# A change to a kernel

A Trainium2 kernel in raw Bass. Each change is traced through the code before it is run; then its result is given, and at the end why.

## The inputs

From the reference program:

~~~python
kernel_name = 'mk_xattn_ffn_d2_seqx_r8_2a8dde'
~~~

The reference program's inputs, by name, type and shape:

~~~text
x: float32 [2, 512, 128]
ctx_1024: float32 [2, 154, 128]
mask_BxS2_bk0: bool [2, 154]
L0_xattn_Wq: float32 [128, 128]
L0_xattn_bq: float32 [128]
L0_xattn_Wk: float32 [128, 128]
L0_xattn_bk: float32 [128]
L0_xattn_Wv: float32 [128, 128]
L0_xattn_bv: float32 [128]
L0_xattn_Wo: float32 [128, 128]
L0_xattn_bo: float32 [128]
L0_xattn_gamma: float32 [128]
L0_xattn_beta: float32 [128]
L0_ffn_wf: float32 [128, 128]
L0_ffn_uf: float32 [128, 128]
L0_ffn_bf: float32 [128]
L0_ffn_wi: float32 [128, 128]
L0_ffn_ui: float32 [128, 128]
L0_ffn_bi: float32 [128]
L0_ffn_wc: float32 [128, 128]
L0_ffn_uc: float32 [128, 128]
L0_ffn_bc: float32 [128]
L0_ffn_wo: float32 [128, 128]
L0_ffn_uo: float32 [128, 128]
L0_ffn_bo: float32 [128]
L0_ffn_in_c: float32 [128]
L1_xattn_Wq: float32 [128, 128]
L1_xattn_bq: float32 [128]
L1_xattn_Wkv: float32 [128, 256]
L1_xattn_bkv: float32 [256]
L1_xattn_Wo: float32 [128, 128]
L1_xattn_bo: float32 [128]
L1_ffn_Wg: float32 [128, 8]
L1_ffn_bg: float32 [8]
L1_ffn_W1: float32 [8, 128, 256]
L1_ffn_b1: float32 [8, 256]
L1_ffn_W2: float32 [8, 256, 128]
L1_ffn_b2: float32 [8, 128]
~~~

## The kernel

This version passes the check below. Parts that the changes do not touch are left out, as marked.

~~~python
from contextlib import ExitStack
import concourse.bass as bass
from concourse import mybir
P = 128
NB = 2
NJ = 4
T = NJ * P
TK = 154
KB = 32
TKP = P + KB
KR = TK - P
H = 16
HD = P // H
HG = 4
HQ = H // HG
GW = 32
E = 8
HC = 2
EPS_LN = 1e-5
EPS_DEN = 1e-6
MASKED = -1.75 * 2.0 ** 127
QK_SCALE = float(HD) ** -0.5
QB = HG * HD
ROW_ONE = 3 * QB
ROWS_SCORE = ROW_ONE + 1
NMW = 4 * HG
ROWS_ALL = ROW_ONE + NMW
SEL_K = ((0, ROW_ONE), (2 * QB, ROW_ONE))
SEL_Q = ((4 * QB, ROWS_SCORE), (5 * QB, ROWS_SCORE))
SEL_ON = (0, 1, 4, 6)
SEL_W = 8 * QB + 1
F32 = mybir.dt.float32
F32R = mybir.dt.float32r
BF16 = mybir.dt.bfloat16
U8 = mybir.dt.uint8
U32 = mybir.dt.uint32
ALU = mybir.AluOpType
ACT = mybir.ActivationFunctionType
AX = mybir.AxisListType
W_FFN = ("wf", "wi", "wc", "uf", "ui", "uc", "wo", "uo")
C_BQ0, C_BF, C_BI, C_BC, C_INC, C_BOF, C_BK1, C_BQ1, C_B1 = 0, 1, 2, 3, 4, 5, 6, 7, 8
N_COLS = C_B1 + E * HC
R_BO0, R_GAMMA, R_BETA, R_BO1, R_BG = 0, P, 2 * P, 3 * P, 4 * P
R_BK0, R_BV0, R_BV1 = R_BG + E, R_BG + E + P, R_BG + E + 2 * P
N_ROWS = R_BV1 + P
LN_X, LN_R, LN_X1, LN_X2, LN_X3 = range(5)
N_LN = 5
NJ_DVE = 2
T_NORM0, T_NORM1, T_NORM2, T_NORM3, T_TURN, T_PROJ, T_IN, T_GATE, T_PICK, T_COMB, T_NEXT = range(11)
UNIT_PE = {1: (0, T_NORM0), 3: (0, T_NORM1), 4: (0, T_NORM2), 5: (0, T_NORM3), 7: (0, T_TURN), 9: (0, T_PROJ),
           11: (1, T_NORM0), 13: (0, T_IN), 15: (0, T_GATE), 17: (0, T_COMB), 18: (1, T_NORM1), 21: (1, T_NORM2)}
UNIT_ACT = {8: (0, T_PROJ), 13: (0, T_IN), 15: (0, T_GATE), 18: (0, T_COMB)}
UNIT_DVE = {1: (0, T_NORM0), 3: (0, T_NORM1), 4: (0, T_NORM2), 5: (0, T_NORM3), 9: (0, T_PROJ), 11: (1, T_NORM0),
            12: (0, T_IN), 15: (0, T_GATE), 16: (0, T_PICK), 18: (1, T_NORM1), 21: (1, T_NORM2)}
TAIL_PE = {(0, 1): T_TURN, (0, 3): T_PROJ, (3, 0): T_IN, (3, 2): T_GATE, (5, 2): T_COMB}
TAIL_ACT = {(0, 1): T_PROJ, (2, 2): T_NEXT, (3, 0): T_IN, (4, 0): T_GATE, (5, 2): T_COMB}
TAIL_DVE = {(0, 3): T_PROJ, (2, 2): T_IN, (3, 3): T_GATE, (4, 2): T_PICK}
LN_X3_UNIT = 10
LAG = 4
def two_blocks(nc, x, ctxt, mask, w_ctx, w_l0, w_ffn, w_l1, cols, rows, w1, w2, b2, out):
    with ExitStack() as ctx:
        def sb(name, shape, dt=F32):
            return ctx.enter_context(nc.sbuf_tensor(name, shape, dt))
        bank = [ctx.enter_context(nc.psum_tensor(f"bank{i}", [P, 512], F32)) for i in range(8)]
        def sem(name):
            return ctx.enter_context(nc.semaphore(name))
        x_t = sb("x_t", [P, NB, NJ, P])
        ctx_t = sb("ctx_t", [P, NB, TKP])
        ctx_rep = sb("ctx_rep", [P, NB, HG, KB])
        mask_u = sb("mask_u", [1, NB, TKP], U8)
        wc_s = sb("wc_s", [P, 4 * P])
        w0_s = sb("w0_s", [P, 2 * P])
        wf_s = sb("wf_s", [P, 8 * P])
        w3_s = sb("w3_s", [P, 2 * P + E])
        col = sb("col", [P, N_COLS])
        row = sb("row", [P, N_ROWS])
        w1_s = sb("w1_s", [P, E, HC * P])
        w2_s = sb("w2_s", [P, E, HC, P])
        w1_h = sb("w1_h", [P, E, HC * P], F32R)
        w1_l = sb("w1_l", [P, E, HC * P], F32R)
        w2_h = sb("w2_h", [P, E, HC, P], F32R)
        w2_l = sb("w2_l", [P, E, HC, P], F32R)
        b1_t = sb("b1_t", [E * HC, P])
        b2_s = sb("b2_s", [3 * E, P])
        b2_r = sb("b2_r", [3 * E, P])
# ... lines 86 to 116 left out
        a_n = sb("a_n", [P, NB, NJ, P])
        y_t = sb("y_t", [P, NB, NJ, P])
        x_beta = sb("x_beta", [P, NB, NJ, P])
        a_f = sb("a_f", [P, NB, T])
        q_m = sb("q_m", [P, NB, T])
        q_e = sb("q_e", [P, NB, T])
        q0 = sb("q0", [P, NB, T])
        den = q_e
        rden = q_m
        r_t = sb("r_t", [P, NB, NJ, P])
        x1 = sb("x1", [P, NB, NJ, P])
        z_n = a_n
        z_f = q0
        NPR = 2 * (HG + 1)
        prob = sb("prob", [P, NPR, T])
        g_act = prob[:, 0:NB * 3].rearrange("p (b g) t -> p b g t", b=NB)
        g_f = q_m
        g_i = q_e
        u_f = g_act[:, :, 0]
        cell = y_t[:].rearrange("p b j d -> p b (j d)")
        uo_half = sb("uo_half", [P, P])
        h_f = cell
        x2 = x_t
        x2_bo = x_beta
        s_n = a_n
        s_f = a_f
        q1 = q_m
        q_r1 = q_e
        NH = 2 * HC
        NEC = 3
        pair = sb("pair", [P, 2 * (NH + NEC), T], F32R)
        hid_h, hid_l = pair[:, 0:NH], pair[:, NH:2 * NH]
        ec_h, ec_l = pair[:, 2 * NH:2 * NH + NEC], pair[:, 2 * NH + NEC:]
        keys = pair[:, 0:12].rearrange("p (b n) t -> p b (n t)", b=NB)
        kz = keys[:, :, 0:H * TKP].rearrange("p b (q g k) -> p b q g k", q=HQ, g=HG)
        kz_t = keys[:, :, H * TKP:H * TKP + HQ * P].rearrange("p b (q g k) -> p b q g k", q=HQ, g=HG)
        w1_first = prob[:, NB * 3:].rearrange("p n t -> p (n t)").rearrange("p (e h) -> p e h", e=E)
        q_s = sb("q_s", [P, NB, HQ, T], F32R)
        q_late = sb("q_late", [P, 2, T], F32R)
        q_hl = (pair[:, 12:14], q_late)
        sel = sb("sel", [P, HQ, SEL_W], F32R)
        k_hl = q_late[:, :, 0:NB * TKP]
        k_flat = q_s[:, 1].rearrange("p q t -> p (q t)")[:, 0:NB * HQ * TKP]
        k_f = k_flat.rearrange("p (q b k) -> p b q k", q=HQ, b=NB)
        v1 = k0_m
        v_a = sb("v_a", [P, NB, H, GW])
        v_b = sb("v_b", [P, NB, HQ, HG * GW])
        nmax = sb("nmax", [P, NB, HQ, NJ, HG])
        nm_r1 = sb("nm_r1", [P, NB, HQ, NJ, HG])
        nm_part = sb("nm_part", [P, NB, HQ, NJ, NMW], BF16)
        o_ev = ((q_m[:, 0], q_m[:, 1], q_e[:, 0], q_e[:, 1]), (a_f[:, 0], a_f[:, 1], cell[:, 0], cell[:, 1]))
        rsum = sb("rsum", [P, NB, HQ, NJ * HG])
        o_t = z_n
        o_f = z_f
        x3 = r_t
        e_n = z_n
        e_f = z_f
        ec = early
        logit = sb("logit", [P, NB, NJ, E])
        top_v = sb("top_v", [P, NB, NJ, E])
        top_i = sb("top_i", [P, NB, NJ, E], U32)
        top_f = sb("top_f", [P, NB, NJ, E])
        gap = sb("gap", [P, NB, NJ])
        gap_e = sb("gap_e", [P, NB, NJ])
# ... lines 181 to 288 left out
        st_mm = sem("st_mm")
        prob_ready = sem("prob_ready")
        pv_mm = sem("pv_mm")
        o_ev_ready = sem("o_ev_ready")
        o_normed = sem("o_normed")
        o_turned = sem("o_turned")
        o_ready = sem("o_ready")
        o_tr = sem("o_tr")
        o_f_ready = sem("o_f_ready")
        att1_mm = sem("att1_mm")
        x2_bo_ready = sem("x2_bo_ready")
# ... lines 300 to 307 left out
        logit_mm = sem("logit_mm")
        gap_ready = sem("gap_ready")
        top_ready = sem("top_ready")
        gap_exp = sem("gap_exp")
        comb_ready = sem("comb_ready")
        comb_tr = sem("comb_tr")
        comb_f_ready = sem("comb_f_ready")
        comb_b_mm = sem("comb_b_mm")
        ec_ready = sem("ec_ready")
        ec_hi = sem("ec_hi")
        ec_lo = sem("ec_lo")
        h1_mm = sem("h1_mm")
        hid_hi = sem("hid_hi")
        hid_lo = sem("hid_lo")
        y_mm = sem("y_mm")
        y_f_ready = sem("y_f_ready")
        y_tr = sem("y_tr")
        res_ready = sem("res_ready")
        stored = sem("stored")
        UPB = H + HQ
        UNITS = [(hq, i) for hq in range(HQ) for i in range(HG + 1)]
        UNITS_ALL = NB * UPB
        RING = (0, 1, 6, 7)
        ST = (0, 1, 6)
        PV = 4
        TB = (2, 3)
        XP = ((4, 5), (2, 3))
        K_BANK = (0, 2, 3)
        K_PAIRS = [range(3 * k, min(3 * k + 3, HQ * NB)) for k in range(3)]
        OUT = ((0, slice(0, NJ), XP[0][1]), (1, slice(0, NJ // 2), XP[1][1]), (1, slice(NJ // 2, NJ), XP[0][0]))
        NM = NB * HQ
        SPM = 2 * NJ
        ITEMS = [("turn", 0), ("proj", 0), ("turn", 1), ("proj", 1), ("query", 0), ("query", 1)]
        ITEMS += [("score", n) for n in range(SPM)] + [("query", 2), ("max", 0)]
        for m in range(1, NM):
            part = [("score", m * SPM + n) for n in range(SPM)]
            if m + 2 < NM:
                part.append(("query", m + 2))
            if m > 1:
                part.insert(4, ("max", m - 1))
            ITEMS += part
        ITEMS.append(("max", NM - 1))
        FIRST = 6
        ALONE = ITEMS.index(("max", 0)) + 6
        PER_UNIT = (3, 2, 2, 2, 2)
        def items_upto(u):
            a, i = divmod(u + 1, HG + 1)
            return min(len(ITEMS), ALONE + a * sum(PER_UNIT) + sum(PER_UNIT[:i]))
        def items_after(u):
            return range(items_upto(u - 1) if u >= 0 else 0, items_upto(u))
        for m in range(NM):
            assert ITEMS.index(("max", m)) < items_upto(m * (HG + 1) - 2 if m else -1)
        ITEM_BANK, BEFORE, LAST = [], [], {}
        for i in range(len(ITEMS)):
            ring = (2, 3, 5, 7) if i < items_upto(UPB - 1) else (5, 7)
            ITEM_BANK.append(ring[i % len(ring)])
            BEFORE.append(LAST.get(ITEM_BANK[i]))
            LAST[ITEM_BANK[i]] = i
        def item_bank(kind, m):
            return bank[ITEM_BANK[ITEMS.index((kind, m))]]
        def spread_bank(n):
            return XP[1][1] if n < 2 or n >= E else XP[0][1]
        def pv_done(u):
            return u // (HG + 1) * 2 + (2 if u % (HG + 1) == HG else 1)
        block = ctx.enter_context(nc.Block())
        @block.sync
        def _(sp):
            for b in range(NB):
                sp.dma_start(x_t[:, b], x[b].rearrange("(p j) d -> p j d", j=NJ)).then_inc(ld_x[b], 16)
            sp.wait_ge(ld_ctx, 32)
            sp.dma_start(row[:], rows.partition_broadcast(P)).then_inc(ld_row, 16)
            sp.dma_start(w0_s[:], w_l0).then_inc(ld_w0, 16)
            sp.dma_start(wf_s[:], w_ffn).then_inc(ld_wf, 16)
            sp.dma_start(w3_s[:], w_l1).then_inc(ld_w3, 16)
            for p in range(3):
                sp.dma_start(b2_s[p * E:(p + 1) * E], b2).then_inc(ld_b2, 16)
            sp.dma_start(w1_s[:], w1.rearrange("e d h -> d e h")).then_inc(ld_w1, 16)
            sp.dma_start(w1_first[:], w1[:, 0, :].partition_broadcast(P)).then_inc(ld_w1, 16)
            sp.dma_start(w2_s[:], w2.rearrange("e (c p) d -> p e c d", p=P)).then_inc(ld_w2, 16)
            sp.wait_ge(w1_based, 4)
            sp.wait_ge(b1_ready, 1)
            sp.dma_start(w1_s[0:1].rearrange("q e (c p) -> q (e c) p", c=HC), b1_t[:]).then_inc(ld_b1, 16)
            for k, (b, tiles, _) in enumerate(OUT):
                sp.wait_ge(res_ready, k + 1)
                sp.dma_start(out[b].rearrange("(p j) d -> p j d", j=NJ)[:, tiles], res[:, b, tiles]).then_inc(stored, 16)
            sp.wait_ge(stored, 16 * len(OUT))
        @block.gpsimd
        def _(pool):
            steps = [0]
            def link(ins):
                steps[0] += 1
                ins.then_inc(pool_step, 1)
                pool.wait_ge(pool_step, steps[0])
# ... lines 401 to 407 left out
            def rstd_of(n, b):
                k = n * NB + b
                pool.wait_ge(var_ready, k + 1)
                pool.tensor_tensor(rstd[:, n, b], vare[:, n, b], m_half[:], ALU.pow).then_inc(rstd_ready, 1)
                pool.wait_ge(rstd_ready, k + 1)
                pool.wait_ge(mean_ready, k + 1)
                pool.tensor_tensor(mean_rstd[:, n, b], neg_mean[:, n, b], rstd[:, n, b], ALU.mult)\
                    .then_inc(mean_rstd_ready, 1)
            def weight_lo(k):
                pool.wait_ge(w_hi, k + 1)
                w, h, lo = (w2_s, w2_h, w2_l) if k < 4 else (w1_s, w1_h, w1_l)
                s = slice(2 * (k % 4), 2 * (k % 4) + 2)
                pool.tensor_tensor(lo[:, s], w[:, s], h[:, s].bitcast(F32), ALU.subtract).then_inc(w_lo, 1)
            def add_rows(dst, src, off, b, done):
                v = row[:, off:off + P].rearrange("p (o d) -> p o d", o=1).broadcast_to([P, NJ, P])
                pool.tensor_tensor(dst[:, b], src[:, b], v, ALU.add).then_inc(done, 1)
# ... lines 424 to 485 left out
            def scaled_lo(n):
                pool.wait_ge(ec_hi, n + 1)
                pool.tensor_tensor(ec_l[:, n % NEC], ec[:, n % NEC], ec_h[:, n % NEC].bitcast(F32),
                                   ALU.subtract).then_inc(ec_lo, 1)
            def one_row(b):
                pool.wait_ge(logit_mm, b + 1)
                pool.memset(e_f[0:1, b], 1.0).then_inc(e_one, 1)
            rstd_of(LN_X3, 0)
            one_row(0)
            for n in range(NEC):
                scaled_lo(n)
            for n in range(NB * E - NEC):
                if n == 1:
                    rstd_of(LN_X3, 1)
                if n == E - NEC:
                    one_row(1)
                scaled_lo(n + NEC)
        @block.scalar
        def _(act):
# ... lines 505 to 508 left out
            def copy_out(src, dst, ready, n, done):
                act.wait_ge(ready, n)
                nc.scalar.activation(dst, src, ACT.Copy).then_inc(done, 1)
            def weight_hi(k):
                act.wait_ge(ld_w2 if k < 4 else ld_b1, 16)
                w, h = (w2_s, w2_h) if k < 4 else (w1_s, w1_h)
                s = slice(2 * (k % 4), 2 * (k % 4) + 2)
                nc.scalar.activation(h[:, s], w[:, s], ACT.Copy).then_inc(w_hi, 1)
            def values_out(b):
                act.wait_ge(v0_ready, b + 1)
                nc.scalar.activation(v1[:, b, 0], bank[b][:, 2 * P:3 * P], ACT.Copy)
                nc.scalar.activation(v1[:, b, 1], bank[2 + b][:, 2 * P:3 * P], ACT.Copy).then_inc(v1_ready, 1)
            def normalise(n, b, src, dst, ready, first=NJ_DVE):
                act.wait_ge(mean_rstd_ready, n * NB + b + 1)
                for j in range(first, NJ):
                    last = nc.scalar.activation(dst[:, b, j], src(b, j), ACT.Identity,
                                                bias=mean_rstd[:, n, b, j:j + 1], scale=rstd[:, n, b, j:j + 1])
                last.then_inc(ready, 1)
            def key_exp(b):
                act.wait_ge(k0_neg, b + 1)
                nc.scalar.activation(k0_e[:, b], k0_m[:, b], ACT.Exp).then_inc(k0_exp, 1)
            def query_exp(b):
                act.wait_ge(q0_mm, b + 1)
                if b == 0:
                    act.wait_ge(bq0_ready, 1)
                nc.scalar.activation(q_m[:, b], bank[6 + b][:], ACT.Relu, bias=bq0_neg[:], scale=-1.0)\
                  .then_inc(q0_neg, 1)
                act.wait_ge(q0_neg, b + 1)
                nc.scalar.activation(q_e[:, b], q_m[:, b], ACT.Exp, scale=-1.0).then_inc(q0_exp, 1)
            def denominator(b):
                act.wait_ge(kv0_ready, b + 1)
                act.wait_ge(q0_ready, b + 1)
                nc.scalar.activation(den[:, b], q0[:, b], ACT.Identity, bias=eps_den[:],
                                     scale=kv0[:, b, P:P + 1]).then_inc(den_ready, 1)
# ... lines 543 to 593 left out
            for step in range(NB):
                bias = gate0 if step == 0 else gate1
                for g in range(3):
                    if step == 0 and g == 2:
                        copy_out(bank[7][:], z_f[:, 1], z_tr, 2, z_f_ready)
                    act.wait_ge(gates_mm, 3 * step + g + 1)
                    nc.scalar.activation(g_act[:, step, g], bank[3 * step + g][:], ACT.Tanh,
                                         bias=bias[:, g:g + 1], scale=1.0 if g == 2 else 0.5).then_inc(gates_act, 1)
                if step == 0:
                    for k in range(8):
# ... lines 604 to 608 left out
            def turn_out(b):
                copy_out(item_bank("turn", b)[:], s_f[:, b], s_tr, b + 1, s_f_ready)
            def query_hi(b):
                act.wait_ge(q1_mm, b + 1)
                if b == 1:
                    act.wait_ge(k_mm, len(K_PAIRS))
                nc.scalar.activation(q_hl[b][:, 0], item_bank("proj", b)[:], ACT.Identity, bias=col[:, C_BQ1:C_BQ1 + 1],
                                     scale=1.0).then_inc(q_hi, 1)
            def query_out(m):
                b, q = divmod(m, HQ)
                act.wait_ge(q_mm, m + 1)
                if b == 1:
                    act.wait_ge(kz_ready, 2 * HG)
                nc.scalar.activation(q_s[0:ROWS_SCORE, b, q], item_bank("query", m)[0:ROWS_SCORE], ACT.Identity,
                                     bias=one_row[:], scale=1.0).then_inc(q_ready, 1)
            def max_out(m):
                b, q = divmod(m, HQ)
                src = item_bank("max", m)[ROW_ONE:ROWS_ALL, 0:T // 2].bitcast(BF16)
                copy_out(src, q_s[ROW_ONE:ROWS_ALL, b, q], nm_tr, m + 1, nm_f_ready)
            def item(i):
                kind, m = ITEMS[i]
                if kind == "turn":
                    turn_out(m)
                elif kind == "proj":
                    query_hi(m)
                elif kind == "query":
                    query_out(m)
                elif kind == "max":
                    max_out(m)
            def exps(u):
                act.wait_ge(st_mm, u + 1)
                if u >= NPR:
                    act.wait_ge(pv_mm, pv_done(u - NPR))
                nc.scalar.activation(prob[:, u % NPR], bank[ST[u % 3]][:], ACT.Exp).then_inc(prob_ready, 1)
            def group_out(m):
                b, hq = divmod(m, HQ)
                act.wait_ge(pv_mm, pv_done(b * UPB + hq * (HG + 1) + HG))
                nc.scalar.activation(o_ev[b][hq], bank[PV][:], ACT.Copy).then_inc(o_ev_ready, 1)
            def tail(b, piece):
                first = bank[TB[0]][:]
                if piece == T_PROJ:
                    copy_out(first, o_f[:, b], o_tr, b + 1, o_f_ready)
                elif piece == T_IN:
                    copy_out(first, e_f[:, b], e_tr, b + 1, e_f_ready)
                elif piece == T_NEXT:
                    normalise(LN_X3, b, lambda b, j: x3[:, b, j], e_n, e_ready_act)
                elif piece == T_GATE:
                    act.wait_ge(gap_ready, b + 1)
                    nc.scalar.activation(gap_e[:, b], gap[:, b], ACT.Exp).then_inc(gap_exp, 1)
                elif piece == T_COMB:
                    copy_out(bank[TB[0]][0:3 * E, 0:T // 2].bitcast(BF16), comb_f[:, b], comb_tr, b + 1,
                             comb_f_ready)
            def scaled_hi(n):
                act.wait_ge(ec_ready, n + 1)
                nc.scalar.activation(ec_h[:, n % NEC], ec[:, n % NEC], ACT.Copy).then_inc(ec_hi, 1)
            def hidden(n, c):
                g = n * HC + c
                act.wait_ge(h1_mm, g + 1)
                if g >= NH:
                    act.wait_ge(y_mm, (g - NH) // HC + 1)
                nc.scalar.activation(hid_h[:, g % NH], bank[RING[g % 4]][:], ACT.Relu).then_inc(hid_hi, 1)
            for b in range(NB):
                normalise(LN_X2, b, lambda b, j: x2[:, b, j], s_n, s_ready_act)
                if b == 0:
                    item(0)
            for i in range(1, FIRST):
                item(i)
            for u in range(-1, UNITS_ALL + LAG + 1):
                if 0 <= u < UNITS_ALL:
                    exps(u)
                if u < UNITS_ALL:
                    for i in items_after(u):
                        if i >= FIRST:
                            item(i)
                m, late = divmod(u - LAG - 1, HG + 1)
                if late == HG and m >= 0:
                    group_out(m)
                if u - UPB in UNIT_ACT:
                    tail(*UNIT_ACT[u - UPB])
                if u in (UNITS_ALL, UNITS_ALL + 2):
                    scaled_hi((u - UNITS_ALL) // 2)
            for c in range(HC):
                hidden(0, c)
            scaled_hi(2)
            for n in range(NB * E):
                for i in range(HC + 1):
                    if (n, i) in TAIL_ACT:
                        tail(1, TAIL_ACT[n, i])
                    if i < HC and n + 1 < NB * E:
                        hidden(n + 1, i)
                    elif i == HC and n + NEC < NB * E:
                        scaled_hi(n + NEC)
                if n == E:
                    copy_out(bank[XP[0][0]][:], y_f[:, 0], y_mm, E, y_f_ready)
            for k, (_, tiles, _) in enumerate(OUT[1:]):
                c = slice(tiles.start * P, tiles.stop * P)
                copy_out(bank[XP[1][0]][:, c], y_f[:, 1, c], y_mm, NB * E, y_f_ready)
        @block.tensor
        def _(pe):
            def transposes(dst, src, done):
                for j in range(NJ):
                    last = pe.transpose(dst[:, j * P:(j + 1) * P], src[:, j], ident[:])
                last.then_inc(done, 1)
            pe.wait_ge(ld_ctx, 32)
            pe.wait_ge(pad_ready, 1)
            for b in range(NB):
                pe.matmul(bank[b][:, 0:3 * P], ctx_t[:, b, 0:P], wc_s[:, 0:3 * P], start=True, stop=True)\
                  .then_inc(ctx_a_mm, 1)
                if b == 0:
                    pe.wait_ge(ctx_rep_ready, 1)
                pe.matmul(bank[2 + b][:, 0:3 * P], ctx_rep[:, b], wc_s[:, 0:3 * P], start=True, stop=True)\
                  .then_inc(ctx_b_mm, 1)
            pe.wait_ge(consts_ready, 3)
            for b in range(NB):
                pe.wait_ge(a_ready, b + 1)
# ... lines 724 to 741 left out
            def numerator(b):
                pe.wait_ge(kv0_ready, b + 1)
                pe.wait_ge(q0_ready, b + 1)
                pe.matmul(bank[6 + b][:], kv0[:, b, 0:P], q0[:, b], start=True, stop=True).then_inc(num_mm, 1)
            def project(b):
                pe.wait_ge(u_ready, b + 1)
                for j in range(NJ):
                    last = pe.matmul(bank[4 + b][:, j * P:(j + 1) * P], u_f[:, b, j * P:(j + 1) * P],
                                     w0_s[:, P:2 * P], start=True, stop=True)
                last.then_inc(att0_mm, 1)
            def select(out, windows, q, parts):
                for k, (at, n) in enumerate(windows):
                    mm = pe.matmul(out[0:n], sel[:, q, at:at + n], parts[:, k], start=k == 0, stop=k == 1)
                return mm
            numerator(0)
            pe.wait_ge(v1_ready, NB)
# ... lines 758 to 807 left out
            def turn_in(b):
                pe.wait_ge(s_ready, b + 1)
                pe.wait_ge(s_ready_act, b + 1)
                transposes(item_bank("turn", b), s_n[:, b], s_tr)
            def project_q(b):
                pe.wait_ge(s_f_ready, b + 1)
                pe.matmul(item_bank("proj", b)[:], w3_s[:, 0:P], s_f[:, b], start=True, stop=True).then_inc(q1_mm, 1)
            def query(m):
                b, q = divmod(m, HQ)
                pe.wait_ge(q_lo, b + 1)
                select(item_bank("query", m)[:], SEL_Q, q, q_hl[b]).then_inc(q_mm, 1)
            def scores(n):
                m, i = divmod(n, SPM)
                b, q = divmod(m, HQ)
                j, g = i // 2, i % 2 * 2
                if i == 0:
                    pe.wait_ge(q_ready, m + 1)
                if n == 0:
                    pe.wait_ge(kz_ready, 2 * HG)
                pe.matmul(item_bank("score", n)[:, 0:2 * TK].rearrange("p (g k) -> p g k", k=TK),
                          q_s[0:ROWS_SCORE, b, q, j * P:(j + 1) * P], kz[0:ROWS_SCORE, b, q, g:g + 2, 0:TK],
                          start=True, stop=True).then_inc(score_mm, 1)
            def max_turn(m):
                b, q = divmod(m, HQ)
                pe.wait_ge(nm_parts, m + 1)
                to = item_bank("max", m)[ROW_ONE:ROWS_ALL, 0:T // 2].bitcast(BF16)
                for j in range(NJ):
                    last = pe.transpose(to[:, j * P:(j + 1) * P], nm_part[:, b, q, j], ident_b[:])
                last.then_inc(nm_tr, 1)
            def wait_item(i):
                kind, m = ITEMS[i]
                pe.wait_ge({"turn": s_f_ready, "proj": q_lo, "query": q_ready, "score": max_taken,
                            "max": nm_f_ready}[kind], m + 1)
            def item(i):
                if BEFORE[i] is not None:
                    wait_item(BEFORE[i])
                kind, m = ITEMS[i]
                {"turn": turn_in, "proj": project_q, "query": query, "score": scores, "max": max_turn}[kind](m)
            def st(u):
                b, n = divmod(u, UPB)
                hq, i = UNITS[n]
                pe.wait_ge(nm_f_ready, b * HQ + hq + 1)
                if u >= 3:
                    pe.wait_ge(prob_ready, u - 2)
                stack = kz[0:ROWS_ALL, b, hq, i, 0:P] if i < HG else kz_t[0:ROWS_ALL, b, hq].rearrange("p g k -> p (g k)")
                pe.matmul(bank[ST[u % 3]][:], stack, q_s[0:ROWS_ALL, b, hq], start=True, stop=True).then_inc(st_mm, 1)
            def pv(u):
                b, n = divmod(u, UPB)
                hq, i = UNITS[n]
                m = b * HQ + hq
                o = bank[PV]
                if i < HG - 1:
                    return
                pe.wait_ge(prob_ready, u + 1)
                if i == HG - 1:
                    if m == 0:
                        pe.wait_ge(v_ready, 1)
                    if m >= 1:
                        pe.wait_ge(o_ev_ready, m)
                    for g in range(HG):
                        last = pe.matmul(o[GW * g:GW * g + GW], v_a[:, b, hq * HG + g], prob[:, (u - i + g) % NPR],
                                         start=True, stop=False)
                else:
                    last = pe.matmul(o[:], v_b[:, b, hq], prob[:, u % NPR], start=False, stop=True)
                last.then_inc(pv_mm, 1)
            def tail(b, piece):
                first, second = (bank[i] for i in TB)
                if piece <= T_NORM3:
                    hq = piece - T_NORM0
                    pe.wait_ge(o_ev_ready, b * HQ + hq + 1)
                    if b == 1:
                        pe.wait_ge(*((o_f_ready, 1), (gap_ready, 1), (comb_f_ready, 1), (ec_ready, 2))[hq])
                    if b == 0 and hq < 2:
                        wait_item(LAST[TB[hq]])
                    if hq >= 2:
                        pe.wait_ge(o_normed, b * HQ + hq - 1)
                    for j in range(NJ):
                        last = pe.transpose(bank[TB[hq % 2]][:, j * P:(j + 1) * P],
                                            o_ev[b][hq][:, j * P:(j + 1) * P], ident[:])
                    last.then_inc(o_turned, 1)
                elif piece == T_TURN:
                    pe.wait_ge(o_ready, b + 1)
                    transposes(first, o_t[:, b], o_tr)
                elif piece == T_PROJ:
                    pe.wait_ge(o_f_ready, b + 1)
                    for j in range(NJ):
                        last = pe.matmul(second[:, j * P:(j + 1) * P], o_f[:, b, j * P:(j + 1) * P],
                                         w3_s[:, P:2 * P], start=True, stop=True)
                    last.then_inc(att1_mm, 1)
                elif piece == T_IN:
                    pe.wait_ge(e_ready, b + 1)
                    if b == 1:
                        pe.wait_ge(e_ready_act, 1)
                    pe.wait_ge(o_normed, HQ + 1)
                    transposes(first, e_n[:, b], e_tr)
                elif piece == T_GATE:
                    pe.wait_ge(e_f_ready, b + 1)
                    for j in range(NJ):
                        last = pe.matmul(second[:, j * E:(j + 1) * E], e_f[:, b, j * P:(j + 1) * P],
                                         w3_s[:, 2 * P:2 * P + E], start=True, stop=True)
                    last.then_inc(logit_mm, 1)
                elif piece == T_COMB:
                    pe.wait_ge(comb_ready, b + 1)
                    comb_ps = first[0:3 * E, 0:T // 2].bitcast(BF16)
                    for j in range(NJ):
                        last = pe.transpose(comb_ps[:, j * P:(j + 1) * P], comb_part[:, b, j], ident_b[:])
                    last.then_inc(comb_tr, 1)
            def comb_spread(n):
                b, e = divmod(n, E)
                if e == 0:
                    pe.wait_ge(comb_f_ready, b + 1)
                    pe.wait_ge(pick_ready, 1)
                pe.wait_ge(*((ec_ready, n) if n else (o_normed, HQ + 2)))
                if n == 2:
                    pe.wait_ge(o_ev_ready, NB * HQ)
                pe.matmul(bank[spread_bank(n)][:], pick_e[:, e], comb_f[:, b], start=True, stop=True)\
                  .then_inc(comb_b_mm, 1)
            def up(n, c):
                e, g = n % E, n * HC + c
                if c == 0:
                    pe.wait_ge(ec_lo, n + 1)
                if g == 0:
                    pe.wait_ge(prob_ready, UNITS_ALL)
                    pe.wait_ge(w_lo, 8)
                if g >= 4:
                    pe.wait_ge(hid_lo, g - 3)
                o = bank[RING[g % 4]][:]
                wh, wl = w1_h[:, e, c * P:(c + 1) * P], w1_l[:, e, c * P:(c + 1) * P]
                pe.matmul(o, wh, ec_h[:, n % NEC], start=True, stop=False)
                pe.matmul(o, wh, ec_l[:, n % NEC], start=False, stop=False)
                pe.matmul(o, wl, ec_h[:, n % NEC], start=False, stop=True).then_inc(h1_mm, 1)
            def down(n, c):
                b, e = divmod(n, E)
                y = bank[XP[b][0]][:]
                if e == 0 and c == 0:
                    pe.wait_ge(b2_ready, 1)
                    for k in range(3):
                        pe.matmul(y, b2_part[:, k], comb_f[:, b], start=k == 0, stop=False)
                g = n * HC + c
                pe.wait_ge(hid_lo, g + 1)
                hh, hl = hid_h[:, g % NH], hid_l[:, g % NH]
                pe.matmul(y, w2_h[:, e, c], hh, start=False, stop=False)
                pe.matmul(y, w2_l[:, e, c], hh, start=False, stop=False)
                last = pe.matmul(y, w2_h[:, e, c], hl, start=False, stop=e == E - 1 and c == HC - 1)
                if c == HC - 1:
                    last.then_inc(y_mm, 1)
            def y_turn(k):
                b, tiles, to = OUT[k]
                pe.wait_ge(y_f_ready, k + 1)
                for j in range(tiles.start, tiles.stop):
                    last = pe.transpose(bank[to][:, j * P:(j + 1) * P], y_f[:, b, j * P:(j + 1) * P], ident[:])
                last.then_inc(y_tr, 1)
            for u in range(-1, UNITS_ALL + LAG):
                if 0 <= u < UNITS_ALL:
                    st(u)
                if u >= LAG:
                    pv(u - LAG)
                if u < UNITS_ALL:
                    for i in items_after(u):
                        item(i)
                if u - UPB in UNIT_PE:
                    tail(*UNIT_PE[u - UPB])
                if u in (UNITS_ALL, UNITS_ALL + 2):
                    comb_spread((u - UNITS_ALL) // 2)
            for c in range(HC):
                up(0, c)
            tail(1, T_NORM3)
            comb_spread(2)
            for n in range(NB * E):
                for i in range(2 * HC):
                    if (n, i) in TAIL_PE:
                        tail(1, TAIL_PE[n, i])
                    if i >= HC:
                        down(n, i - HC)
                    elif n + 1 < NB * E:
                        up(n + 1, i)
                    if i == (2 * HC - 1 if n + NEC == E else HC - 1) and n + NEC < NB * E:
                        comb_spread(n + NEC)
                if n == E + 1:
                    y_turn(0)
            y_turn(1)
            y_turn(2)
        @block.vector
        def _(dve):
            steps = [0]
            def link(ins):
                steps[0] += 1
                ins.then_inc(dve_step, 1)
                dve.wait_ge(dve_step, steps[0])
            def ln_stats(n, b, src):
                for j in range(NJ):
                    last = dve.bn_stats(stats[:, n, b, j], src[:, j])
                link(last)
                for j in range(NJ):
                    last = dve.bn_aggr(mv[:, n, b, j], stats[:, n, b, j])
                link(last)
                dve.tensor_scalar(vare[:, n, b], mv[:, n, b, :, 1], EPS_LN, None, ALU.add).then_inc(var_ready, 1)
                dve.tensor_scalar(neg_mean[:, n, b], mv[:, n, b, :, 0], -1.0, None, ALU.mult).then_inc(mean_ready, 1)
            def ln_apply(n, b, src, dst, tiles=NJ):
                dve.wait_ge(rstd_ready, n * NB + b + 1)
                for j in range(tiles):
                    last = dve.scalar_tensor_tensor(out=dst[:, b, j], in0=src[:, b, j], scalar=mv[:, n, b, j, 0:1],
                                                    in1=rstd[:, n, b, j:j + 1].broadcast_to([P, P]),
                                                    op0=ALU.subtract, op1=ALU.mult)
                return last
            def by_tile(ap):
                return ap.rearrange("p (j d) -> p j d", j=NJ)
            dve.memset(ctx_t[:, :, TK:TKP], 0.0).then_inc(pad_ready, 1)
            dve.memset(eps_den[:], EPS_DEN).then_inc(eps_ready, 1)
# ... lines 1017 to 1047 left out
            def keys_values(b):
                dve.wait_ge(ctx_a_mm, b + 1)
                dve.tensor_tensor(k0_b[:, b, 0], bank[b][:, 0:P], row[:, R_BK0:R_BK0 + P], ALU.add)
                dve.wait_ge(ctx_b_mm, b + 1)
                link(dve.tensor_tensor(k0_b[:, b, 1], bank[2 + b][:, 0:P], row[:, R_BK0:R_BK0 + P], ALU.add))
                dve.tensor_scalar(k0_m[:, b], k0_b[:, b], 0.0, None, ALU.min).then_inc(k0_neg, 1)
                dve.tensor_tensor(v0[:, b, 0, 0:P], bank[b][:, P:2 * P], row[:, R_BV0:R_BV0 + P], ALU.add)
                dve.tensor_tensor(v0[:, b, 1, 0:P], bank[2 + b][:, P:2 * P], row[:, R_BV0:R_BV0 + P],
                                  ALU.add).then_inc(v0_ready, 1)
            def keys_phi(b):
                dve.wait_ge(k0_exp, b + 1)
                dve.scalar_tensor_tensor(out=k0[:, b], in0=k0_b[:, b], scalar=1.0, in1=k0_e[:, b],
                                         op0=ALU.add, op1=ALU.max).then_inc(k0_ready, 1)
            def state(b):
                dve.wait_ge(kv0_mm, b + 1)
                dve.tensor_copy(kv0[:, b], bank[4 + b][:, 0:P + 1]).then_inc(kv0_ready, 1)
            def queries_phi(b):
                dve.wait_ge(q0_exp, b + 1)
                dve.scalar_tensor_tensor(out=q0[:, b], in0=bank[6 + b][:], scalar=bq0_1[:], in1=q_e[:, b],
                                         op0=ALU.add, op1=ALU.max).then_inc(q0_ready, 1)
            def reciprocal(b):
                dve.wait_ge(den_ready, b + 1)
                dve.reciprocal(rden[:, b], den[:, b]).then_inc(rden_ready, 1)
            def quotient(b):
                dve.wait_ge(rden_ready, b + 1)
                dve.wait_ge(num_mm, b + 1)
                dve.tensor_tensor(u_f[:, b], bank[6 + b][:], rden[:, b], ALU.mult).then_inc(u_ready, 1)
# ... lines 1075 to 1091 left out
            def residual(b):
                dve.wait_ge(att0_mm, b + 1)
                dve.wait_ge(a_bo_ready, b + 1)
                dve.tensor_tensor(y_t[:, b], by_tile(bank[4 + b][:]), y_t[:, b], ALU.add).then_inc(r_ready, 1)
                dve.wait_ge(r_ready, b + 1)
                ln_stats(LN_R, b, y_t[:, b])
# ... lines 1098 to 1127 left out
            for step in range(NB):
                dve.wait_ge(gates_act, 3 * step + 1)
                if step == 0:
                    dve.tensor_scalar(g_f[:, 0], g_act[:, 0, 0], 1.0, c0_half[:], ALU.add, ALU.mult)
                else:
                    dve.scalar_tensor_tensor(out=g_f[:, 1], in0=g_act[:, 1, 0], scalar=1.0, in1=cell[:, 0],
                                             op0=ALU.add, op1=ALU.mult)
                dve.wait_ge(gates_act, 3 * step + 3)
                link(dve.scalar_tensor_tensor(out=g_i[:, step], in0=g_act[:, step, 1], scalar=1.0,
                                              in1=g_act[:, step, 2], op0=ALU.add, op1=ALU.mult))
                dve.scalar_tensor_tensor(out=cell[:, step], in0=g_i[:, step], scalar=0.5 if step == 0 else 1.0,
                                         in1=g_f[:, step], op0=ALU.mult, op1=ALU.add).then_inc(cell_ready, 1)
                dve.wait_ge(cell_ready, step + 1)
# ... lines 1141 to 1147 left out
            def query_lo(b):
                dve.wait_ge(q_hi, b + 1)
                dve.scalar_tensor_tensor(out=q_hl[b][:, 1], in0=item_bank("proj", b)[:], scalar=col[:, C_BQ1:C_BQ1 + 1],
                                         in1=q_hl[b][:, 0].bitcast(F32), op0=ALU.add, op1=ALU.subtract)\
                   .then_inc(q_lo, 1)
            def maximum(n):
# ... lines 1154 to 1157 left out
                dve.tensor_reduce(nmax[:, b, q, j, g:g + 2],
                                  item_bank("score", n)[:, 0:2 * TK].rearrange("p (h k) -> p h k", k=TK),
                                  AX.X, ALU.max, negate=True).then_inc(max_taken, 1)
                if i == SPM - 1:
                    whole, rest = nmax[:, b, q], nm_r1[:, b, q]
# ... lines 1163 to 1168 left out
            def tail(b, piece):
                first, second = (bank[i] for i in TB)
                if piece <= T_NORM3:
                    hq = piece - T_NORM0
                    dve.wait_ge(o_turned, b * HQ + hq + 1)
                    view = bank[TB[hq % 2]][:].rearrange("p (n c) -> p n c", c=GW)
                    link(dve.reciprocal(rsum[:, b, hq], view[:, :, HD]))
                    f = slice(hq * HG * HD, (hq + 1) * HG * HD)
                    dve.tensor_tensor(o_t[:, b, :, f].rearrange("p j (g d) -> p j g d", d=HD),
                                      view[:, :, 0:HD].rearrange("p (j g) d -> p j g d", j=NJ),
                                      rsum[:, b, hq].rearrange("p (j g o) -> p j g o", j=NJ, o=1)
                                      .broadcast_to([P, NJ, HG, HD]), ALU.mult).then_inc(o_normed, 1)
                    if piece == T_NORM3:
                        dve.wait_ge(o_normed, (b + 1) * HQ)
                        dve.memset(o_done[:], 0.0).then_inc(o_ready, 1)
                elif piece == T_PROJ:
                    dve.wait_ge(att1_mm, b + 1)
                    dve.wait_ge(x2_bo_ready, b + 1)
                    dve.tensor_tensor(x3[:, b], by_tile(second[:]), x2_bo[:, b], ALU.add).then_inc(x3_ready, 1)
                    dve.wait_ge(x3_ready, b + 1)
                    ln_stats(LN_X3, b, x3[:, b])
                elif piece == T_IN:
                    ln_apply(LN_X3, b, x3, e_n, (NJ, NJ_DVE)[b]).then_inc(e_ready, 1)
                elif piece == T_GATE:
                    dve.wait_ge(logit_mm, b + 1)
                    bg = row[:, R_BG:R_BG + E].rearrange("p (o e) -> p o e", o=1).broadcast_to([P, NJ, E])
                    link(dve.tensor_tensor(logit[:, b], second[:, 0:NJ * E].rearrange("p (j e) -> p j e", j=NJ),
                                           bg, ALU.add))
                    for j in range(NJ):
                        last = dve.max(top_v[:, b, j], logit[:, b, j])
                    link(last)
                    dve.tensor_tensor(gap[:, b], top_v[:, b, :, 1], top_v[:, b, :, 0], ALU.subtract)\
                       .then_inc(gap_ready, 1)
                    for j in range(NJ):
                        last = dve.max_index(top_i[:, b, j], top_v[:, b, j], logit[:, b, j])
                    link(last)
                    dve.tensor_copy(top_f[:, b], top_i[:, b]).then_inc(top_ready, 1)
                elif piece == T_PICK:
                    dve.wait_ge(top_ready, b + 1)
                    iota = iota_f[:].rearrange("p (o e) -> p o e", o=1).broadcast_to([P, NJ, E])
                    def pick(k):
                        return top_f[:, b, :, k:k + 1].broadcast_to([P, NJ, E])
                    def weight(k):
                        return w_top[:, b, k].rearrange("p (j o) -> p j o", o=1).broadcast_to([P, NJ, E])
                    dve.tensor_tensor(hit1[:, b], iota, pick(0), ALU.is_equal)
                    dve.tensor_tensor(hit2[:, b], iota, pick(1), ALU.is_equal)
                    dve.wait_ge(gap_exp, b + 1)
                    link(dve.tensor_scalar(gap_1[:, b], gap_e[:, b], 1.0, None, ALU.add))
                    link(dve.reciprocal(w_top[:, b, 0], gap_1[:, b]))
                    link(dve.tensor_tensor(w_top[:, b, 1], w_top[:, b, 0], gap_e[:, b], ALU.mult))
                    dve.tensor_tensor(hit1w[:, b], hit1[:, b], weight(0), ALU.mult)
                    link(dve.tensor_tensor(hit2w[:, b], hit2[:, b], weight(1), ALU.mult))
                    link(dve.tensor_tensor(comb[:, b], hit1w[:, b], hit2w[:, b], ALU.add))
                    link(dve.tensor_copy(comb_part[:, b, :, 0], comb[:, b]))
                    link(dve.tensor_tensor(comb_r[:, b], comb[:, b], comb_part[:, b, :, 0], ALU.subtract))
                    link(dve.tensor_copy(comb_part[:, b, :, 1], comb_r[:, b]))
                    dve.tensor_tensor(comb_part[:, b, :, 2], comb_r[:, b], comb_part[:, b, :, 1],
                                      ALU.subtract).then_inc(comb_ready, 1)
            def scaled(n):
                b = n // E
                dve.wait_ge(comb_b_mm, n + 1)
                dve.wait_ge(e_one, b + 1)
                if n >= NEC:
                    dve.wait_ge(h1_mm, (n - NEC + 1) * HC)
                dve.tensor_tensor(ec[:, n % NEC], bank[spread_bank(n)][:], e_f[:, b], ALU.mult).then_inc(ec_ready, 1)
            def hidden_lo(g):
                dve.wait_ge(hid_hi, g + 1)
                dve.scalar_tensor_tensor(out=hid_l[:, g % NH], in0=bank[RING[g % 4]][:], scalar=0.0,
                                         in1=hid_h[:, g % NH].bitcast(F32), op0=ALU.max, op1=ALU.subtract)\
                   .then_inc(hid_lo, 1)
            def finish(k):
                b, tiles, to = OUT[k]
                dve.wait_ge(y_tr, k + 1)
                dve.tensor_tensor(res[:, b, tiles], by_tile(bank[to][:])[:, tiles], x3[:, b, tiles], ALU.add)\
                   .then_inc(res_ready, 1)
            for u in range(-1, UNITS_ALL + LAG):
                if u < UNITS_ALL:
                    for i in items_after(u):
                        kind, m = ITEMS[i]
                        if kind == "score":
                            maximum(m)
                        elif kind == "proj":
                            query_lo(m)
                if u - UPB in UNIT_DVE:
                    tail(*UNIT_DVE[u - UPB])
                if u in (UNITS_ALL, UNITS_ALL + 2):
                    scaled((u - UNITS_ALL) // 2)
            hidden_lo(0)
            tail(1, T_NORM3)
            hidden_lo(1)
            scaled(2)
            for n in range(NB * E):
                for i in range(HC + 2):
                    if (n, i) in TAIL_DVE:
                        tail(1, TAIL_DVE[n, i])
                    if i < HC and n + 1 < NB * E:
                        hidden_lo((n + 1) * HC + i)
                    elif i == HC and n + NEC < NB * E:
                        scaled(n + NEC)
                if n == E + 2:
                    finish(0)
            finish(1)
            finish(2)
def kernel(**inputs):
    import numpy as np
    import concourse.bacc as bacc
    from concourse.bass_utils import run_bass_kernel_spmd
    a = {k: np.asarray(v) for k, v in inputs.items()}
    def by_feature(m):
        return m.reshape(m.shape[:-1] + (H, HD)).swapaxes(-1, -2).reshape(m.shape)
    wk1, wv1 = a["L1_xattn_Wkv"][:, :P], a["L1_xattn_Wkv"][:, P:]
    bk1, bv1 = a["L1_xattn_bkv"][:P], a["L1_xattn_bkv"][P:]
    b1 = a["L1_ffn_b1"].reshape(E * HC, P)
    laid = {
        "x": a["x"],
        "ctxt": a["ctx_1024"].transpose(2, 0, 1),
        "mask": a["mask_BxS2_bk0"][None],
        "w_ctx": np.concatenate([a["L0_xattn_Wk"].T, a["L0_xattn_Wv"].T, wv1, by_feature(wk1)], axis=1),
        "w_l0": np.concatenate([a["L0_xattn_Wq"].T, a["L0_xattn_Wo"].T], axis=1),
        "w_ffn": np.concatenate([a["L0_ffn_" + n].T for n in W_FFN], axis=1),
        "w_l1": np.concatenate([by_feature(a["L1_xattn_Wq"]), a["L1_xattn_Wo"], a["L1_ffn_Wg"]], axis=1),
        "cols": np.stack([a["L0_xattn_bq"], a["L0_ffn_bf"], a["L0_ffn_bi"], a["L0_ffn_bc"], a["L0_ffn_in_c"],
# ... lines 1291 to 1299 left out
    for name, v in laid.items():
        v = np.ascontiguousarray(v)
        arrays[f"in_{name}"] = v
        args.append(nc.dram_tensor(f"in_{name}", v.shape, mybir.dt.from_np(v.dtype), kind="ExternalInput").ap())
    args.append(nc.dram_tensor("out_x", (NB, T, P), F32, kind="ExternalOutput").ap())
    two_blocks(nc, *args)
    r = run_bass_kernel_spmd(nc, [arrays], core_ids=[0])
    return r.results[0]["out_x"]
~~~

## The check

Each version is built for the chip and then run in the instruction-level simulator with its race detector on. The run must end, and the outputs must be finite and agree with the reference within bounds. A version can fail by a data race, a semaphore race, a deadlock, NaN or inf, wrong values, a read of memory that it has not written, or a refusal by the build. The simulator fills memory that was never written with NaN and refuses most reads of bytes that still belong to an earlier tile.

## Change 1, to the kernel above

~~~diff
--- before.py
+++ after.py
@@ -47,11 +47,12 @@
 N_LN = 5
 NJ_DVE = 2
 T_NORM0, T_NORM1, T_NORM2, T_NORM3, T_TURN, T_PROJ, T_IN, T_GATE, T_PICK, T_COMB, T_NEXT = range(11)
-UNIT_PE = {1: (0, T_NORM0), 3: (0, T_NORM1), 4: (0, T_NORM2), 5: (0, T_NORM3), 7: (0, T_TURN), 9: (0, T_PROJ),
-           11: (1, T_NORM0), 13: (0, T_IN), 15: (0, T_GATE), 17: (0, T_COMB), 18: (1, T_NORM1), 21: (1, T_NORM2)}
-UNIT_ACT = {8: (0, T_PROJ), 13: (0, T_IN), 15: (0, T_GATE), 18: (0, T_COMB)}
-UNIT_DVE = {1: (0, T_NORM0), 3: (0, T_NORM1), 4: (0, T_NORM2), 5: (0, T_NORM3), 9: (0, T_PROJ), 11: (1, T_NORM0),
-            12: (0, T_IN), 15: (0, T_GATE), 16: (0, T_PICK), 18: (1, T_NORM1), 21: (1, T_NORM2)}
+UNIT_PE = {0: (0, T_NORM0), 1: (0, T_NORM1), 2: (0, T_NORM2), 5: (0, T_NORM3), 6: (0, T_TURN), 8: (0, T_PROJ),
+           10: (1, T_NORM0), 12: (0, T_IN), 13: (0, T_GATE), 17: (0, T_COMB), 18: (1, T_NORM1), 21: (1, T_NORM2)}
+UNIT_ACT = {6: (0, T_PROJ), 12: (0, T_IN), 14: (0, T_GATE), 17: (0, T_COMB)}
+UNIT_DVE = {0: (0, T_NORM0), 1: (0, T_NORM1), 2: (0, T_NORM2), 5: (0, T_NORM3), 8: (0, T_PROJ), 10: (1, T_NORM0),
+            11: (0, T_IN), 13: (0, T_GATE), 14: (0, T_PICK), 18: (1, T_NORM1), 21: (1, T_NORM2)}
+UNIT_SPREAD = {18: 0, 20: 1, 22: 2}
 TAIL_PE = {(0, 1): T_TURN, (0, 3): T_PROJ, (3, 0): T_IN, (3, 2): T_GATE, (5, 2): T_COMB}
 TAIL_ACT = {(0, 1): T_PROJ, (2, 2): T_NEXT, (3, 0): T_IN, (4, 0): T_GATE, (5, 2): T_COMB}
 TAIL_DVE = {(0, 3): T_PROJ, (2, 2): T_IN, (3, 3): T_GATE, (4, 2): T_PICK}
@@ -145,8 +146,8 @@
         NH = 2 * HC
         NEC = 3
         pair = sb("pair", [P, 2 * (NH + NEC), T], F32R)
-        hid_h, hid_l = pair[:, 0:NH], pair[:, NH:2 * NH]
-        ec_h, ec_l = pair[:, 2 * NH:2 * NH + NEC], pair[:, 2 * NH + NEC:]
+        ec_h, ec_l = pair[:, 0:NEC], pair[:, NEC:2 * NEC]
+        hid_h, hid_l = pair[:, 2 * NEC:2 * NEC + NH], pair[:, 2 * NEC + NH:]
         keys = pair[:, 0:12].rearrange("p (b n) t -> p b (n t)", b=NB)
         kz = keys[:, :, 0:H * TKP].rearrange("p b (q g k) -> p b q g k", q=HQ, g=HG)
         kz_t = keys[:, :, H * TKP:H * TKP + HQ * P].rearrange("p b (q g k) -> p b q g k", q=HQ, g=HG)
@@ -348,8 +349,8 @@
             ITEMS += part
         ITEMS.append(("max", NM - 1))
         FIRST = 6
-        ALONE = ITEMS.index(("max", 0)) + 6
-        PER_UNIT = (3, 2, 2, 2, 2)
+        ALONE = ITEMS.index(("max", 0)) + 7
+        PER_UNIT = (2, 2, 2, 2, 2)
         def items_upto(u):
             a, i = divmod(u + 1, HG + 1)
             return min(len(ITEMS), ALONE + a * sum(PER_UNIT) + sum(PER_UNIT[:i]))
@@ -366,7 +367,7 @@
         def item_bank(kind, m):
             return bank[ITEM_BANK[ITEMS.index((kind, m))]]
         def spread_bank(n):
-            return XP[1][1] if n < 2 or n >= E else XP[0][1]
+            return XP[n // E][1]
         def pv_done(u):
             return u // (HG + 1) * 2 + (2 if u % (HG + 1) == HG else 1)
         block = ctx.enter_context(nc.Block())
@@ -685,11 +686,10 @@
                     group_out(m)
                 if u - UPB in UNIT_ACT:
                     tail(*UNIT_ACT[u - UPB])
-                if u in (UNITS_ALL, UNITS_ALL + 2):
-                    scaled_hi((u - UNITS_ALL) // 2)
+                if u - UPB in UNIT_SPREAD:
+                    scaled_hi(UNIT_SPREAD[u - UPB])
             for c in range(HC):
                 hidden(0, c)
-            scaled_hi(2)
             for n in range(NB * E):
                 for i in range(HC + 1):
                     if (n, i) in TAIL_ACT:
@@ -876,7 +876,8 @@
                     hq = piece - T_NORM0
                     pe.wait_ge(o_ev_ready, b * HQ + hq + 1)
                     if b == 1:
-                        pe.wait_ge(*((o_f_ready, 1), (gap_ready, 1), (comb_f_ready, 1), (ec_ready, 2))[hq])
+                        if hq < 3:
+                            pe.wait_ge(*((o_f_ready, 1), (gap_ready, 1), (comb_f_ready, 1))[hq])
                     if b == 0 and hq < 2:
                         wait_item(LAST[TB[hq]])
                     if hq >= 2:
@@ -917,9 +918,10 @@
                 if e == 0:
                     pe.wait_ge(comb_f_ready, b + 1)
                     pe.wait_ge(pick_ready, 1)
-                pe.wait_ge(*((ec_ready, n) if n else (o_normed, HQ + 2)))
-                if n == 2:
-                    pe.wait_ge(o_ev_ready, NB * HQ)
+                if n:
+                    pe.wait_ge(ec_ready, n)
+                else:
+                    wait_item(LAST[XP[0][1]])
                 pe.matmul(bank[spread_bank(n)][:], pick_e[:, e], comb_f[:, b], start=True, stop=True)\
                   .then_inc(comb_b_mm, 1)
             def up(n, c):
@@ -941,6 +943,8 @@
                 y = bank[XP[b][0]][:]
                 if e == 0 and c == 0:
                     pe.wait_ge(b2_ready, 1)
+                    if b == 0:
+                        pe.wait_ge(o_ev_ready, NB * HQ)
                     for k in range(3):
                         pe.matmul(y, b2_part[:, k], comb_f[:, b], start=k == 0, stop=False)
                 g = n * HC + c
@@ -967,12 +971,11 @@
                         item(i)
                 if u - UPB in UNIT_PE:
                     tail(*UNIT_PE[u - UPB])
-                if u in (UNITS_ALL, UNITS_ALL + 2):
-                    comb_spread((u - UNITS_ALL) // 2)
+                if u - UPB in UNIT_SPREAD:
+                    comb_spread(UNIT_SPREAD[u - UPB])
             for c in range(HC):
                 up(0, c)
             tail(1, T_NORM3)
-            comb_spread(2)
             for n in range(NB * E):
                 for i in range(2 * HC):
                     if (n, i) in TAIL_PE:
@@ -1251,12 +1254,11 @@
                             query_lo(m)
                 if u - UPB in UNIT_DVE:
                     tail(*UNIT_DVE[u - UPB])
-                if u in (UNITS_ALL, UNITS_ALL + 2):
-                    scaled((u - UNITS_ALL) // 2)
+                if u - UPB in UNIT_SPREAD:
+                    scaled(UNIT_SPREAD[u - UPB])
             hidden_lo(0)
             tail(1, T_NORM3)
             hidden_lo(1)
-            scaled(2)
             for n in range(NB * E):
                 for i in range(HC + 2):
                     if (n, i) in TAIL_DVE:
~~~

### Trace

1. The diff, hunk by hunk.
   - Schedule tables: the `UNIT_PE`, `UNIT_ACT` and `UNIT_DVE` tails move earlier (banks 2 and 3). `UNIT_SPREAD = {18: 0, 20: 1, 22: 2}` is new.
   - `pair`: `ec_h` 0:3, `ec_l` 3:6, `hid_h` 6:10, `hid_l` 10:14.
   - Items: `ALONE` is +7 and `PER_UNIT` is all 2, which alters `ITEM_BANK`, `BEFORE` and `LAST`.
   - `spread_bank`: n 0..7 use bank 5, n 8..15 bank 3.
   - ACT, PE and DVE: spreads 0, 1, 2 run at u = 38, 40, 42, and the late `scaled_hi(2)`, `comb_spread(2)`, `scaled(2)` go.
   - PE waits: `(ec_ready, 2)` leaves T_NORM3, and `(o_normed, HQ + 2)` and `(o_ev_ready, 8)` leave `comb_spread`. `wait_item(LAST[XP[0][1]])` enters there, and `o_ev_ready` enters `down`.

2. Item counts. The first part has 6+8+2 = 16, m=1 has 9, m=2..5 have 10 each, m=6,7 have 9 each, plus the last max: 84. The indices of max 0..7 are 15, 29, 39, 49, 59, 69, 78, 83. `items_upto(-1)` is 15+7 = 22. For m ≥ 1, `items_upto(5m-2)` is 22+10(m-1)+8 = 20+10m: 30, 40, 50, 60, 70, 80, then 84 by the min. Each exceeds its index, by one for m=1..5. The assert holds. The last item is issued at u=30 (22+60+2 = 84).

3. Item banks. `items_upto(19)` is 62, so items 0..61 use (2,3,5,7) and 62..83 use (5,7). Item 60 is on bank 2, 61 on 3, 82 on 5, 83 on 7. Does any item touch bank 2 or 3 once tails start at u=20? Items from 62 on do not, and (0, T_NORM0) and (0, T_NORM1) run `wait_item(LAST[TB[hq]])`: items 60 and 61 are scores 44 and 45, so `max_taken` must reach 45 and 46. DVE issues those maxima by u=19. This closes.

4. Can the denser items hang? PE issues `st(u)`, `pv(u-4)`, then items. ACT issues `exps(u)`, then the same items; DVE takes them in the same order. From u=0 on, a PE item waits only for evacuation of an earlier item, listed at the same u or before. `exps(u)` needs `st(u)`, already issued, and a PV from unit u-10. `st(5m)` needs max m, issued by 5m-2 on both sides. No cycle.

5. Are the batch 0 tails ready so early? `group_out(m)` runs on ACT at u = 5m+9: 9, 14, 19, 24. NORM0..3 on PE run at 20, 21, 22, 25, needing `o_ev_ready` 1..4. NORM2 also waits `o_normed` 1 and NORM3 waits 2, freeing banks 2 and 3. `T_TURN` at 26 waits `o_ready` from DVE at 25; ACT copies at 26 after its items; `T_PROJ` on PE and DVE is at 28. No engine waits on its own later instruction.

6. Next, (1, T_NORM0) at 30: `group_out(4)` is at 29, and bank 2 is free through `o_f_ready` 1. DVE `T_IN` is at 31. PE `T_IN` at 32 waits `e_ready` and `o_normed` 5, so bank 2 has been read. PE and DVE `T_GATE` are at 33. ACT's `gap_e` and DVE's pick are both at 34: ACT waits only `gap_ready` from DVE's 33. `T_COMB` is at 37 on PE and ACT. (1, T_NORM1) at 38 waits `gap_ready` 1, so bank 3's logits were read, and `o_ev_ready` 6 from u=34. (1, T_NORM2) at 41 waits `comb_f_ready` 1 and `o_ev_ready` 7 from u=39. All close.

7. T_NORM3 of batch 1 lost `(ec_ready, 2)`. Does bank 3 still need it? Spreads 0 and 1 no longer use bank 3. Its previous use is (1, T_NORM1), and `pe.wait_ge(o_normed, b * HQ + hq - 1)` asks for 6, that tail's DVE read. This closes.

8. Spread 0 on bank 5. XP[0][1] is 5 and `LAST[5]` is 82, score 63, so the wait is `max_taken` ≥ 64, after the last DVE read of the bank. Earlier bank 5 items are chained by `BEFORE`. Spread 1 waits `ec_ready` 1, spread 2 waits 2, and so on to spread 7. The Trainium skill's PSUM page says access by two engines to one bank and quadrant must be kept apart; each reuse here follows the DVE read. Spread 8 waits `ec_ready` 8 and `comb_f_ready` 2, which follows batch 1's gate read of bank 3. `y_turn(0)` into bank 5 at n=9 comes after the `ec_ready` 8 wait. This closes.

9. Bank 4. `down(0, 0)` is the first overwrite after PV and waits `o_ev_ready` 8; (1, T_NORM3), earlier on PE, waits it too. `group_out(7)` is on ACT at u=44, inside range(-1, 45), before `hidden(0, 0)`. Nothing uses bank 4 between. The removed wait is replaced.

10. The `pair` overlay is the riskiest place. Keys of batch 0 fill slots 0..5 (16·160+4·128 = 3072 = 6·512) and those of batch 1 slots 6..11; slots 12..13 hold `q_hl[0]`. `scaled_hi(0)` at u=38 writes slot 0 while batch 1 stacks are still read by st(39). Is slot 0 still wanted? Only batch 0 units (u ≤ 19) and scores read it, and ACT has passed `st_mm` ≥ 39. The Trainium skill's TensorE page says matmuls complete in program order, so those reads are over. Pool's `ec_l` in slots 3..5 follows `ec_hi`. The old layout put `ec_h` in slots 8..10, which would have clashed at u=38; the new one does not.

11. `hid_h` in slots 6..9 is first written after `exps(39)` waited `st_mm` 40. `hid_l` in 10..13 follows `hid_hi`, and the batch 0 queries that read 12..13 ended long before. 2·NEC+2·NH = 14 slots, the full size. Dtypes are unchanged.

12. Spread order across engines at u=38: PE NORM1, then spread 0; DVE NORM1, then `scaled(0)`; ACT then `scaled_hi(0)`. `comb_f_ready` comes from ACT at 37 and `e_one` from Pool after `logit_mm` 1. At u=42 PE first does `pv(38)`, needing `o_ev_ready` 7 from ACT's 39, then spread 2. ACT at 42 waits for DVE, DVE for PE; neither waits on ACT's u=43 or 44. Pool takes `scaled_lo(0..2)` in order. PE and DVE ranges end at 43, so key 42 is reached.

13. `ec` slots: `scaled(3)` waits `h1_mm` 2, which implies both reads of slot 0 and the product that used `ec_h[0]`. What `early` aliases is in left-out lines, as is any use of `LN_X3_UNIT`; the printed lines show no conflict from writing it two units sooner.

14. Forecast: the riskiest new access is ACT's write of `ec_h` at u=38 during batch 1 attention. `act.wait_ge(st_mm, u + 1)` together with the move to the batch 0 slots closes it; bank 5 is closed by `wait_item(LAST[XP[0][1]])`. No fault was found in the printed lines, so a pass is expected.

Verdict before the run: it passes the check (chance of passing: 88 in 100).

### Result

The version passed the check.

## Why change 1 passed

A near version failed with a data race:

~~~text
RaceCondition: Single-core race (core 0)
WRITE(pair) without proper synchronization with prior op READ(pair) which is PE instruction #320, but this WRITE is only synchronized with PE instructions through #319.
Prior Instruction I-1309 :  PE Matmult wait:S[prob_ready]>=37 out=[dt.float32@bank0_set:[[512, 128], [1, 512]]] in=[dt.float32r@q_s_set+3584:[[4096, 112], [1, 512]], dt.float32r@pair_set+6016:[[7168, 112], [1, 128]]] start_tensor_calc=True stop_tensor_calc=True tile_size=(128, 128) tile_position=(0, 0)  update:S[st_mm]++1
[cut]
~~~

From that version to this one:

~~~diff
--- before.py
+++ after.py
@@ -147,6 +147,6 @@
         NEC = 3
         pair = sb("pair", [P, 2 * (NH + NEC), T], F32R)
-        hid_h, hid_l = pair[:, 0:NH], pair[:, NH:2 * NH]
-        ec_h, ec_l = pair[:, 2 * NH:2 * NH + NEC], pair[:, 2 * NH + NEC:]
+        ec_h, ec_l = pair[:, 0:NEC], pair[:, NEC:2 * NEC]
+        hid_h, hid_l = pair[:, 2 * NEC:2 * NEC + NH], pair[:, 2 * NEC + NH:]
         keys = pair[:, 0:12].rearrange("p (b n) t -> p b (n t)", b=NB)
         kz = keys[:, :, 0:H * TKP].rearrange("p b (q g k) -> p b q g k", q=HQ, g=HG)
~~~

The riskiest place is `pair`, where the scaled FFN inputs overlay the attention keys while batch 1 still runs. `UNIT_SPREAD` moves spread 0 to u = 38, but `st(39)` is issued on PE after it.

The near version had `ec_l` in slots 11..13. Its message names a float32r read at `pair` element 6016, which is 3072 + 2560 + 3·128: `kz_t` of batch 1, hq 3, in slot 11, written to bank 0 with `prob_ready` ≥ 37, hence `st(39)`. The write is not named. It is likely Pool's `scaled_lo(0)` into `ec_l[:, 0]`, also slot 11. That write is ordered through `ec_hi`, `ec_ready` and `comb_b_mm`, so likely only up to `comb_spread(0)`, the instruction before `st(39)`.

`ec_h, ec_l = pair[:, 0:NEC], pair[:, NEC:2 * NEC]` puts both in batch 0's slots 0..5, last read by `st(19)`; ACT has already waited for `st_mm` ≥ 39. Batch 1's slots go to `hid_h` and `hid_l`, written only after `exps(39)` waited for `st_mm` 40. The kernel before the change kept the old layout safely, since its `scaled_hi(0)` ran at u = 40, after that same wait.

The deciding rule, from code and message: a write needs a wait covering the last reader of its bytes on another engine.

On a chip. No chip run of this version is shown, and a pass in the simulator leaves that open.

The trace in hindsight. The forecast was right. Step 10 decided it, by placing spread 0 in batch 0's slots while `st(39)` is outstanding, and step 11 closed the rest of `pair`.

Step 10 is false in one clause: "The old layout put `ec_h` in slots 8..10, which would have clashed at u=38". At u = 38 ACT writes only slot 8, elements 1024..1535 of batch 1's keys, belonging to hq 1 and 2, last read by `st(31)` (hq 2, i = 1, whose keys start at element 1440). The clash was in slot 11, `ec_l`.

The pass settles, for the checker, the doubt in step 13, which rested on left-out lines: what `early` aliases. The bank and item counts of steps 2, 3 and 8 recount correctly.

To carry over. When a stage is moved ahead of the last reads of a buffer it overlays, work out for every half of the new data, Pool's low part as well as ACT's high part, which slot it takes and whether the wait before it covers that slot's last reader.
